# A change to a kernel

A Trainium2 kernel in Tile. Each change is traced through the code before it is run; then its result is given, and at the end why.

## The reference

~~~python
import numpy as np
import jax
import jax.numpy as jnp
def _softmax(x, axis=-1):
    return jax.nn.softmax(x, axis=axis)
def _gelu(x):
    return jax.nn.gelu(x, approximate=True)
def _silu(x):
    return jax.nn.silu(x)
def _sigmoid(x):
    return jax.nn.sigmoid(x)
def _layernorm(x, axis=-1, eps=1e-05):
    m = jnp.mean(x, axis=axis, keepdims=True)
    v = jnp.var(x, axis=axis, keepdims=True)
    return (x - m) / jnp.sqrt(v + eps)
def _scatter_add(tgt, idx, src, axis=0):
    return tgt.at[idx].add(src)
def _segment_sum(src, seg, n):
    return jax.ops.segment_sum(src, seg, n)
kernel_name = 'mk_recurrent_d1_jaxref_r4_cfdb0b'
def setup_inputs(seed: int=0):
    np.random.seed(seed)
    _w = jnp.asarray
    def _L0_attn_setup():
        import jax, jax.numpy as jnp
        import numpy as np
        B, T, D, H = (4, 512, 256, 16)
        HD = D // H
        def l2_norm(x, eps=1e-12):
            return x / jnp.maximum(jnp.linalg.norm(x, axis=-1, keepdims=True), eps)
        key = jax.random.key(seed)
        ks = jax.random.split(key, 11)
        std = 0.02
        w = lambda k, shape: jax.random.normal(k, shape, jnp.float32) * std
        return dict(x=jax.random.normal(ks[0], (B, T, D), jnp.float32), Wq=w(ks[1], (D, D)), Wk=w(ks[2], (D, D)), Wv=w(ks[3], (D, D)), Wgamma=w(ks[4], (D, H)), Wf1=w(ks[5], (D, HD)), Wf2=w(ks[6], (HD, D)), Wog1=w(ks[7], (D, HD)), Wog2=w(ks[8], (HD, D)), norm_w=jnp.ones((D,), jnp.float32), Wo=w(ks[9], (D, D)))
    _L0_attn_in = _L0_attn_setup()
    def _L0_ffn_setup():
        import jax, jax.numpy as jnp
        import numpy as np
        B, S, D = (2, 512, 256)
        E, K, DFF = (8, 2, 4 * 256)
        EPS_GATE = 1e-08
        EPS_LN = 1e-05
        key = jax.random.key(seed)
        ks = jax.random.split(key, 4)
        scaled = lambda k, shape, fan: jax.random.normal(k, shape, jnp.float32) / np.sqrt(fan).astype(np.float32)
        return {'x': jax.random.normal(ks[0], (B, S, D), jnp.float32), 'Wg': scaled(ks[1], (D, E), D), 'bg': jnp.zeros((E,), jnp.float32), 'W1': scaled(ks[2], (E, D, DFF), D), 'b1': jnp.zeros((E, DFF), jnp.float32), 'W2': scaled(ks[3], (E, DFF, D), DFF), 'b2': jnp.zeros((E, D), jnp.float32), 'gamma': jnp.ones((D,), jnp.float32), 'beta': jnp.zeros((D,), jnp.float32)}
    _L0_ffn_in = _L0_ffn_setup()
    _d = {'L0_attn_x': _L0_attn_in['x'], 'L0_attn_Wq': _L0_attn_in['Wq'], 'L0_attn_Wk': _L0_attn_in['Wk'], 'L0_attn_Wv': _L0_attn_in['Wv'], 'L0_attn_Wgamma': _L0_attn_in['Wgamma'], 'L0_attn_Wf1': _L0_attn_in['Wf1'], 'L0_attn_Wf2': _L0_attn_in['Wf2'], 'L0_attn_Wog1': _L0_attn_in['Wog1'], 'L0_attn_Wog2': _L0_attn_in['Wog2'], 'L0_attn_norm_w': _L0_attn_in['norm_w'], 'L0_attn_Wo': _L0_attn_in['Wo'], 'L0_ffn_Wg': _L0_ffn_in['Wg'], 'L0_ffn_bg': _L0_ffn_in['bg'], 'L0_ffn_W1': _L0_ffn_in['W1'], 'L0_ffn_b1': _L0_ffn_in['b1'], 'L0_ffn_W2': _L0_ffn_in['W2'], 'L0_ffn_b2': _L0_ffn_in['b2'], 'L0_ffn_gamma': _L0_ffn_in['gamma'], 'L0_ffn_beta': _L0_ffn_in['beta']}
    _x0 = _d['L0_attn_x']
    _d['L0_attn_x'] = jax.random.normal(jax.random.fold_in(jax.random.key(seed), 1), (8, 512, 256), dtype=_x0.dtype)
    del _x0
    return _d
def reference(L0_attn_x, L0_attn_Wq, L0_attn_Wk, L0_attn_Wv, L0_attn_Wgamma, L0_attn_Wf1, L0_attn_Wf2, L0_attn_Wog1, L0_attn_Wog2, L0_attn_norm_w, L0_attn_Wo, L0_ffn_Wg, L0_ffn_bg, L0_ffn_W1, L0_ffn_b1, L0_ffn_W2, L0_ffn_b2, L0_ffn_gamma, L0_ffn_beta):
    def _L0_attn_ref(x, Wq, Wk, Wv, Wgamma, Wf1, Wf2, Wog1, Wog2, norm_w, Wo):
        import jax, jax.numpy as jnp
        import numpy as np
        B, T, D, H = (4, 512, 256, 16)
        HD = D // H
        def l2_norm(x, eps=1e-12):
            return x / jnp.maximum(jnp.linalg.norm(x, axis=-1, keepdims=True), eps)
        b, n, d = x.shape
        q = jax.nn.silu(x @ Wq)
        k = jax.nn.silu(x @ Wk)
        v = x @ Wv
        log_f = jax.nn.log_sigmoid(x @ Wf1 @ Wf2)
        gamma = -jax.nn.sigmoid(x @ Wgamma)
        q = q.reshape(b, n, H, HD)
        k = l2_norm(k.reshape(b, n, H, HD))
        v = v.reshape(b, n, H, HD)
        gk = log_f.reshape(b, n, H, HD)
        a = k * gamma[..., None] * jnp.exp(gk)
        def step(S, inp):
            qt, kt, vt, at, gkt = inp
            S = S * jnp.exp(gkt)[..., None]
            sab = jnp.einsum('bhk,bhkv->bhv', at, S)
            S = S + kt[..., None] * (sab[..., None, :] + vt[..., None, :])
            ot = jnp.einsum('bhk,bhkv->bhv', qt, S)
            return (S, ot)
        seq = tuple((jnp.moveaxis(t, 1, 0) for t in (q, k, v, a, gk)))
        S0 = jnp.zeros((b, H, HD, HD), x.dtype)
        _, o = jax.lax.scan(step, S0, seq)
        o = jnp.moveaxis(o, 0, 1).reshape(b, n, d)
        o = o * jax.nn.sigmoid(x @ Wog1 @ Wog2)
        mu = o.mean(-1, keepdims=True)
        var = ((o - mu) ** 2).mean(-1, keepdims=True)
        o = (o - mu) * jax.lax.rsqrt(var + 1e-05) * norm_w
        return o @ Wo
    def _L0_ffn_ref(x, Wg, bg, W1, b1, W2, b2, gamma, beta):
        import jax, jax.numpy as jnp
        import numpy as np
        B, S, D = (2, 512, 256)
        E, K, DFF = (8, 2, 4 * 256)
        EPS_GATE = 1e-08
        EPS_LN = 1e-05
        b, s, d = x.shape
        xf = x.reshape(-1, d)
        T = xf.shape[0]
        num_experts = Wg.shape[1]
        logits = xf @ Wg + bg
        w = jax.nn.softmax(logits, axis=-1)
        top_w, top_idx = jax.lax.top_k(w, K)
        top_w = top_w / (top_w.sum(axis=-1, keepdims=True) + EPS_GATE)
        cw = jnp.zeros((T, num_experts), xf.dtype).at[jnp.arange(T)[:, None], top_idx].add(top_w)
        out = jnp.zeros_like(xf)
        for e in range(num_experts):
            h = jax.nn.gelu(xf @ W1[e] + b1[e], approximate=False)
            y = h @ W2[e] + b2[e]
            out = out + cw[:, e:e + 1] * y
        mu = out.mean(axis=-1, keepdims=True)
        var = out.var(axis=-1, keepdims=True)
        out = (out - mu) / jnp.sqrt(var + EPS_LN) * gamma + beta
        return out.reshape(b, s, d)
    x = L0_attn_x
    xn = _layernorm(x, axis=-1)
    s = _L0_attn_ref(xn, L0_attn_Wq, L0_attn_Wk, L0_attn_Wv, L0_attn_Wgamma, L0_attn_Wf1, L0_attn_Wf2, L0_attn_Wog1, L0_attn_Wog2, L0_attn_norm_w, L0_attn_Wo)
    g = _silu(_L0_ffn_ref(xn, L0_ffn_Wg, L0_ffn_bg, L0_ffn_W1, L0_ffn_b1, L0_ffn_W2, L0_ffn_b2, L0_ffn_gamma, L0_ffn_beta))
    x = x + s * g
    return x
_drawn_inputs = setup_inputs
def setup_inputs(seed=0):
    import zlib
    import numpy as np
    out = dict(_drawn_inputs(seed))
    spreads = {'L0_attn_norm_w': (1.0, 0.2),
     'L0_ffn_bg': (0.0, 0.1),
     'L0_ffn_b1': (0.0, 0.365),
     'L0_ffn_b2': (0.0, 0.1),
     'L0_ffn_gamma': (1.0, 0.2),
     'L0_ffn_beta': (0.0, 0.404)}
    factors = {'L0_attn_Wgamma': 8.0,
     'L0_attn_Wf1': 8.0,
     'L0_attn_Wf2': 8.0,
     'L0_attn_Wog1': 8.0,
     'L0_attn_Wog2': 8.0}
    for name, (base, spread) in spreads.items():
        noise = np.random.default_rng([zlib.crc32(name.encode()), seed]).standard_normal(out[name].shape)
        drawn = base * np.exp(spread * noise) if base else spread * noise
        out[name] = jnp.asarray(drawn.astype(out[name].dtype))
    for name, factor in factors.items():
        out[name] = (out[name] * factor).astype(out[name].dtype)
    return out
~~~

## The kernel

This version passes the check below. Parts that the changes do not touch are left out, as marked.

~~~python
from contextlib import ExitStack
import concourse.bass as bass
import concourse.tile as tile
from concourse import mybir
from concourse.masks import make_identity
from concourse._compat import with_exitstack
F32 = mybir.dt.float32
I32 = mybir.dt.int32
AF = mybir.ActivationFunctionType
ALU = mybir.AluOpType
AX = mybir.AxisListType
PSUM = bass.MemoryType.PSUM
DRAM = bass.MemoryType.DRAM
P = 128
NB = 64
CS = [16, 16, 16, 16, 16, 16, 16, 16]
HB = 4
TS = 256
# ... lines 19 to 42 left out
):
    nc = tc.nc
    B, T, D = x.shape
    H = Wgamma.shape[1]
    HD = D // H
    E, _, DFF = W1.shape
    KD = D // P
    NF = DFF // P
    NTB = T // NB
    NP = B * NB // P
    NT = NTB * NP
    HP = P // HD
    SB = HB * HD
    NSB = P // SB
    NX = 2 * NT * P // TS + E - 1
    assert B * H == P and KD == 2 and 2 * NB == P and B * NB == 512 and NP == 4
    assert len(CS) == NTB and NSB <= 4 and 2 * SB <= P
    const = ctx.enter_context(tc.tile_pool(name="const", bufs=1))
    dram = ctx.enter_context(tc.tile_pool(name="dram", bufs=1, space=DRAM))
    ps_c = ctx.enter_context(tc.tile_pool(name="ps_c", bufs=1, space=PSUM))
    ps_p = ctx.enter_context(tc.tile_pool(name="ps_p", bufs=4, space=PSUM))
# ... lines 64 to 77 left out
    nc.vector.tensor_reduce(
        heads,
        ident.rearrange("p (s h k) -> p h s k", h=HB, k=HD),
        AX.XY,
        ALU.add,
    )
    xs_dram = dram.tile([NX * TS, D], F32, name="xs_dram")
    y_dram = dram.tile([NX * TS, D], F32, name="y_dram")
    kqd_d, g_d, og_d, v_d, fq_d, pc_d, kt_d, ro_d, o_d = ([] for _ in range(9))
    for s, C in enumerate(CS):
        for to, shape, name in (
            (kqd_d, [3, P, HD, NB], "kqd"),
            (g_d, [P, NB], "g"),
            (og_d, [HD, B * NB], "og"),
            (v_d, [B // 2, NB, 2, D], "v"),
            (fq_d, [P, HD, 2 * NB], "fq"),
            (pc_d, [P, HD, NB // C], "pc"),
            (kt_d, [NB, P, HD], "kt"),
            (ro_d, [B // 2, NB // C, 2 * C, 2 * D], "ro"),
            (o_d, [P, NB, HD], "o"),
        ):
            to.append(dram.tile(shape, F32, name=f"{name}_{s}"))
    cw = const.tile([P, NT, E], F32, name="cw")
    share = const.tile([P, 2, NT], F32, name="share")
    slot = const.tile([P, 2, NT], I32, name="slot")
    owner = const.tile([P, NX], I32, name="owner")
    bias = const.tile([P, NX, NF], F32, name="bias")
    wo_sb = const.tile([P, KD, D], F32, name="wo_sb")
    wog2_sb = const.tile([HD, D], F32, name="wog2_sb")
    b2_sb = const.tile([E, D], F32, name="b2_sb")
# ... lines 108 to 114 stand in the diff
        return ap.rearrange("(c bb) t d -> bb t c d", bb=2)[bb, s * NB : (s + 1) * NB]
    prologue = ctx.enter_context(ExitStack())
    tokens = prologue.enter_context(tc.tile_pool(name="tokens", bufs=1, side="right"))
    xn = tokens.tile([P, NT, D], F32, name="xn")
    b1T = tokens.tile([P, E * NF], F32, name="b1T")
    projecting = ExitStack()
    setup = projecting.enter_context(tc.tile_pool(name="setup", bufs=2, side="right"))
    def load_weight(name, w, n):
# ... lines 123 to 132 stand in the diff
            nc.vector.bn_stats(st, xt[:, n])
            nc.vector.bn_aggr(mv[:, n], st)
        rstd = setup.tile([P, NP], F32, name="rstd")
        nc.scalar.activation(rstd, mv[:, :, 1], AF.Sqrt, bias=eps)
        nc.vector.reciprocal(rstd, rstd)
        for n in range(NP):
            nc.vector.tensor_scalar(
# ... lines 140 to 148 stand in the diff
        )
    wf2_sb = setup.tile([HD, D], F32, name="wf2_sb", bufs=1)
# ... lines 151 to 161 stand in the diff
            for n in range(NP):
                nc.tensor.transpose(
# ... lines 164 to 169 stand in the diff
                    pg[:, (s * NP + n) * E : (s * NP + n + 1) * E],
                    xT[:, j, n * P : (n + 1) * P],
                    wg_sb[:, j],
# ... lines 173 to 178 stand in the diff
                nc.tensor.matmul(
                    pp[: hi - lo], w[:, j, lo:hi], xT[:, j], start=(j == 0), stop=(j == KD - 1)
                )
            return pp
        def stage():
            return setup.tile([P, B * NB], F32, tag="stage", name="st_p", bufs=4)
        def spread(dst, piece, src):
            rows = dst.rearrange("(b h) k t -> h k b t", h=H)[piece * HP : (piece + 1) * HP]
            nc.sync.dma_start(
                rows.rearrange("h k b t -> (h k) b t"), src.rearrange("p (b t) -> p b t", b=B)
            )
        pfg = project_by(wfg_sb, 0, 64 + HD)
        f1 = setup.tile([HD, B * NB], F32, name="f1", bufs=1)
        nc.scalar.copy(f1, pfg[:HD])
        gs = setup.tile([64 + HD, B * NB], F32, name="gs", bufs=1)
        nc.scalar.activation(gs[32 : 32 + H], pfg[32 : 32 + H], AF.Sigmoid)
        nc.scalar.copy(gs[64:], pfg[64 : 64 + HD])
# ... lines 196 to 200 left out
        for i in range(KD):
# ... lines 202 to 206 left out
        for n, w in ((0, wk_sb), (1, wq_sb)):
            for i in range(KD):
# ... lines 209 to 212 left out
        for n in range(0, NP, 2):
            pv = bank("pv")
            for k in range(2):
                for j in range(KD):
                    nc.tensor.matmul(
                        pv[:, k * D : (k + 1) * D],
                        xT[:, j, (n + k) * P : (n + k + 1) * P],
                        wv_sb[:, j],
                        start=(j == 0),
                        stop=(j == KD - 1),
                    )
# ... lines 224 to 257 stand in the diff
        step = 1
        while step < NT:
            t = gp.tile(shape, F32, tag="sums", name="sums", bufs=2)
            nc.vector.tensor_copy(t[:, :step], sums[-1][:, :step])
            nc.vector.tensor_tensor(
                t[:, step:], sums[-1][:, step:], sums[-1][:, : NT - step], ALU.add
            )
            sums.append(t)
            step *= 2
        upto = sums[-1]
        before = gp.tile(shape, F32, name="before")
        nc.vector.tensor_tensor(before, upto, both, ALU.subtract)
        pr = ps_p.tile([P, 512], F32, tag="ps", name="pr")
        flat = "p n e -> p (n e)"
        nc.tensor.matmul(pr[:, : NT * E], ones, before.rearrange(flat), start=True, stop=False)
        nc.tensor.matmul(pr[:, : NT * E], upper, both.rearrange(flat), start=False, stop=True)
        pn = ps_p.tile([P, 512], F32, tag="ps", name="pn")
        nc.tensor.matmul(pn[:, :E], ones, upto[:, NT - 1], start=True, stop=True)
        full = gp.tile([P, E], F32, name="full")
        whole = gp.tile([P, E], I32, name="whole")
        nc.vector.tensor_scalar_add(full, pn[:, :E], float(TS - 1))
# ... lines 279 to 284 left out
        end = full
        step = 1
        while step < E:
            t = gp.tile([P, E], F32, tag="end", name="end", bufs=2)
            nc.vector.tensor_copy(t[:, :step], end[:, :step])
            nc.vector.tensor_tensor(t[:, step:], end[:, step:], end[:, : E - step], ALU.add)
            end = t
            step *= 2
        base = gp.tile([P, E], F32, name="base")
        nc.vector.tensor_tensor(base, end, full, ALU.subtract)
        row = gp.tile(shape, F32, name="row")
        nc.vector.tensor_tensor(
# ... lines 297 to 299 left out
            ALU.add,
        )
        rowf = gp.tile([P, 2, NT], F32, name="rowf")
        for i, hot in enumerate((hot1, hot2)):
            at = gp.tile(shape, F32, tag="sums", name="at", bufs=2)
            nc.vector.tensor_tensor(at, hot, row, ALU.mult)
            nc.vector.tensor_reduce(rowf[:, i], at, AX.X, ALU.add)
        nc.vector.tensor_copy(slot, rowf)
        first = gp.tile([P, NX], I32, name="first")
        nc.gpsimd.iota(first, [[TS, NX]], base=0, channel_multiplier=0)
        firstf = gp.tile([P, NX], F32, name="firstf")
        nc.vector.tensor_copy(firstf, first)
        tiles = [P, NX, E]
        past = gp.tile(tiles, F32, name="past")
        nc.vector.tensor_tensor(
            past,
            firstf.unsqueeze(2).to_broadcast(tiles),
            end.unsqueeze(1).to_broadcast(tiles),
            ALU.is_ge,
        )
        which = gp.tile([P, NX], F32, name="which")
        nc.vector.tensor_reduce(which, past, AX.X, ALU.add)
        nc.vector.tensor_scalar_min(which, which, float(E - 1))
        nc.vector.tensor_copy(owner, which)
        number = gp.tile([P, E], I32, name="number")
        nc.gpsimd.iota(number, [[1, E]], base=0, channel_multiplier=0)
        numberf = gp.tile([P, E], F32, name="numberf")
        nc.vector.tensor_copy(numberf, number)
        nc.vector.tensor_tensor(
            past,
            which.unsqueeze(2).to_broadcast(tiles),
            numberf.unsqueeze(1).to_broadcast(tiles),
            ALU.is_equal,
        )
        pick = [P, NX, NF, E]
        picked = gp.tile(pick, F32, name="picked")
        nc.vector.tensor_tensor(
            picked,
            past.unsqueeze(2).to_broadcast(pick),
            b1T.rearrange("p (e f) -> p f e", e=E).unsqueeze(1).to_broadcast(pick),
# ... lines 340 to 347 stand in the diff
            rank = gp.tile([P, E], F32, name="rank")
            for e in range(E):
                nc.gpsimd.memset(rank[:, e : e + 1], float(E - e))
            lg = gp.tile(shape, F32, name="lg")
            nc.vector.tensor_tensor(
                lg,
                pg[:, : NT * E].rearrange("p (n e) -> p n e", e=E),
                bg_sb.unsqueeze(1).to_broadcast(shape),
                ALU.add,
            )
            m = gp.tile([P, NT], F32, name="m")
            nc.vector.tensor_reduce(m, lg, AX.X, ALU.max)
            nc.vector.tensor_tensor(lg, lg, wide(m), ALU.subtract)
            w = gp.tile(shape, F32, name="w")
            nc.scalar.activation(w, lg, AF.Exp)
            tot = gp.tile([P, NT], F32, name="tot")
            nc.vector.tensor_reduce(tot, w, AX.X, ALU.add)
            nc.vector.reciprocal(tot, tot)
            nc.vector.tensor_tensor(w, w, wide(tot), ALU.mult)
            def first_of_largest(v, name):
                top = gp.tile([P, NT], F32, name=f"top{name}")
                nc.vector.tensor_reduce(top, v, AX.X, ALU.max)
                hot = gp.tile(shape, F32, name=f"hot{name}")
                nc.vector.tensor_tensor(hot, v, wide(top), ALU.is_equal)
                nc.vector.tensor_tensor(
                    hot, hot, rank.unsqueeze(1).to_broadcast(shape), ALU.mult
                )
                first = gp.tile([P, NT], F32, name=f"first{name}")
                nc.vector.tensor_reduce(first, hot, AX.X, ALU.max)
                nc.vector.tensor_tensor(hot, hot, wide(first), ALU.is_equal)
                return top, hot
            top1, hot1 = first_of_largest(w, "1")
            rest = gp.tile(shape, F32, name="rest")
            nc.vector.scalar_tensor_tensor(rest, hot1, -2.0, w, ALU.mult, ALU.add)
            top2, hot2 = first_of_largest(rest, "2")
            nc.vector.tensor_tensor(cw, hot1, hot2, ALU.add)
            route(gp, wide, hot1, hot2, cw)
            den = gp.tile([P, NT], F32, name="den")
            nc.vector.tensor_tensor(den, top1, top2, ALU.add)
            nc.vector.tensor_scalar_add(den, den, 1e-8)
            nc.vector.reciprocal(den, den)
            nc.vector.tensor_tensor(share[:, 0], top1, den, ALU.mult)
            nc.vector.tensor_tensor(share[:, 1], top2, den, ALU.mult)
            nc.vector.tensor_tensor(cw, cw, w, ALU.mult)
            nc.vector.tensor_tensor(cw, cw, wide(den), ALU.mult)
    def scatter():
        for n in range(NT):
            for i in range(2):
                ins = nc.gpsimd.indirect_dma_start(
                    out=xs_dram[:, :],
                    out_offset=bass.IndirectOffsetOnAxis(ap=slot[:, i, n : n + 1], axis=0),
                    in_=xn[:, n],
                    in_offset=None,
                )
                tc.declare_no_dep(
                    ins.ins, group="scatter", reason="no two tokens have the same row"
                )
                tc.add_to_no_dep_group("scatter", ins.ins)
    def fine(s):
# ... lines 407 to 420 stand in the diff
            for m in shape:
                size *= m
            axes = "abcd"[: len(shape)]
# ... lines 424 to 467 stand in the diff
            fq_d[s].rearrange("(g h) k x -> (h k) g x", h=HP),
# ... lines 469 to 477 stand in the diff
                    Z[:, :, :i, C:],
                    Z[:, :, :i, C:],
                    step[:, 2, i].unsqueeze(2).to_broadcast([P, n, i, HD]),
                    ALU.mult,
                )
                pr = scratch([n, i, HD])
                nc.vector.tensor_tensor(
                    pr,
                    Z[:, :, :i, C:],
                    step[:, 0, i].unsqueeze(2).to_broadcast([P, n, i, HD]),
                    ALU.mult,
                )
                nc.vector.tensor_reduce(A[:, :, i, :i], pr, AX.X, ALU.add)
            pr = scratch([n, i + 1, HD])
            nc.vector.tensor_tensor(
                pr,
                Z[:, :, : i + 1, C:],
                step[:, 1, i].unsqueeze(2).to_broadcast([P, n, i + 1, HD]),
# ... lines 496 to 502 stand in the diff
            nc.vector.tensor_tensor(
                pr,
                Z[:, :, l, l:].unsqueeze(2).to_broadcast([P, n, l, w]),
                A[:, :, l, :l].unsqueeze(3).to_broadcast([P, n, l, w]),
# ... lines 507 to 540 stand in the diff
                        VZ[lo : lo + C],
                        v_d[s][q, at].rearrange("(c i) b d -> i c (b d)", i=C),
                    )
                    nc.sync.dma_start(
                        KT[lo : lo + C],
# ... lines 546 to 555 stand in the diff
                            S[lo : lo + SB, q, m],
                            start=True,
# ... lines 558 to 564 stand in the diff
                ro.rearrange(shape, m=4, v=SB),
                p1.rearrange("p b m v -> p m b v"),
                VZ[:, c % GC].rearrange(shape, m=4, v=SB),
# ... lines 568 to 579 stand in the diff
                                p4[b * SB : (b + 1) * SB, q, m],
                                KT[32 * q : 32 * q + C, c % GC, lo : lo + SB],
                                ro[32 * q : 32 * q + C, lo : lo + SB],
# ... lines 583 to 590 stand in the diff
                        S.rearrange(flat)[:, :, at],
                        p4.rearrange(flat)[:, :, at],
                        heads[:, h : h + 1],
                        dec.rearrange(flat)[:, :, at],
                        ALU.mult,
                        ALU.add,
                    )
                state[0] = S
            if c % 2 == 1:
                for q in range(4):
                    nc.sync.dma_start(
                        ro_d[s][q, c - 1 : c + 1].rearrange("c r d -> r c d"),
                        RO[32 * q : 32 * q + 2 * C],
                    )
            yield
# ... lines 606 to 612 stand in the diff
                ro_d[s][q].rearrange("c r (p v) -> p (c r) v", v=HD),
            )
# ... lines 615 to 621 stand in the diff
                Z[:, :, j, j:C].unsqueeze(3).to_broadcast(shape),
                ro[:, :, j].unsqueeze(2).to_broadcast(shape),
                ALU.mult,
            )
            o = ro[:, :, C + j :]
            nc.vector.tensor_tensor(o, o, pr, ALU.add)
            yield
        nc.sync.dma_start(
# ... lines 630 to 638 stand in the diff
        for s in range(NTB):
            FA, PcF, Z = made
            n = NB // CS[s]
            beside, total = [], 0
            if last is not None:
                beside.append(output(s - 1, last))
                total += output_steps(s - 1)
            if s + 1 < NTB:
                beside.append(fine(s + 1))
# ... lines 648 to 654 stand in the diff
                        done += 1
                    except StopIteration as e:
                        made = e.value
# ... lines 658 to 664 stand in the diff
        nc.sync.dma_start(
            w1, W1[bass.ds(e, 1)].rearrange("o (j p) f -> p (o j) f", p=P)
        )
        w2 = mp.tile([P, NF, D], F32, name="w2")
        nc.sync.dma_start(
            w2, W2[bass.ds(e, 1)].rearrange("o (f p) d -> p (o f) d", p=P)
        )
        xs = mp.tile([P, TS // P, D], F32, name="xs")
        nc.sync.dma_start(
            xs, xs_dram[t * TS : (t + 1) * TS].rearrange("(n p) d -> p n d", p=P)
        )
        return w1, w2, xs
    def ffn_tile(mp, t, w1, w2, xs):
        pt = bank("pt").rearrange("p (j t) -> p j t", j=KD)
        for j in range(KD):
# ... lines 680 to 683 left out
        xT = mp.tile([P, KD, TS], F32, name="xT_s")
        nc.scalar.copy(xT, pt)
        yield
        h = mp.tile([P, NF, TS], F32, name="h")
        for f in range(0, NF, 2):
            ph = bank("ph").rearrange("p (k t) -> p k t", k=2)
            for k in range(2):
                for j in range(KD):
                    nc.tensor.matmul(
                        ph[:, k],
                        w1[:, j, (f + k) * P : (f + k + 1) * P],
                        xT[:, j],
                        start=(j == 0),
                        stop=(j == KD - 1),
# ... lines 698 to 701 left out
            yield
        py = bank("py").rearrange("p (n d) -> p n d", d=D)
        for n in range(TS // P):
            for f in range(NF):
                nc.tensor.matmul(
# ... lines 707 to 710 left out
                    stop=(f == NF - 1),
                )
            yield
        y = mp.tile([P, TS // P, D], F32, name="y", bufs=1)
        nc.scalar.copy(y, py)
        nc.sync.dma_start(
            y_dram[t * TS : (t + 1) * TS].rearrange("(n p) d -> p n d", p=P), y
        )
        yield
    def combine(fp, s):
        g = fp.tile([P, NP, D], F32, tag=f"gate{s}", name="gate", bufs=1)
        mv = fp.tile([P, NP, 2], F32, name="mv_g")
        for i in range(NP):
# ... lines 724 to 730 stand in the diff
            ys = []
            for k in range(2):
                y = fp.tile([P, D], F32, name=f"y{k}", bufs=2)
                nc.gpsimd.indirect_dma_start(
                    out=y,
                    out_offset=None,
# ... lines 737 to 739 left out
                ys.append(y)
            nc.vector.scalar_tensor_tensor(
                g[:, i], ys[0], share[:, 0, n : n + 1], pb2[:, :D], ALU.mult, ALU.add
            )
            nc.vector.scalar_tensor_tensor(
                g[:, i], ys[1], share[:, 1, n : n + 1], g[:, i], ALU.mult, ALU.add
            )
            st = fp.tile([P, 6], F32, name="st_g", bufs=4)
            nc.vector.bn_stats(st, g[:, i])
            nc.vector.bn_aggr(mv[:, i], st)
        rstd = fp.tile([P, NP], F32, name="rstd_g")
        nc.scalar.activation(rstd, mv[:, :, 1], AF.Sqrt, bias=eps)
        nc.vector.reciprocal(rstd, rstd)
        for i in range(NP):
            nc.vector.tensor_scalar(
                g[:, i], g[:, i], mv[:, i, 0:1], rstd[:, i : i + 1], ALU.subtract, ALU.mult
            )
        wide = [P, NP, D]
        nc.vector.tensor_tensor(g, g, gam_sb.unsqueeze(1).to_broadcast(wide), ALU.mult)
        nc.vector.tensor_tensor(g, g, bet_sb.unsqueeze(1).to_broadcast(wide), ALU.add)
        nc.scalar.activation(g, g, AF.Silu)
        return g
    def finish(fp, s, g):
        xt = fp.tile([P, NP, D], F32, name="xt_f")
        for bb in range(2):
            nc.sync.dma_start(xt[bb * NB : (bb + 1) * NB], rows_of(x, s, bb))
        og1 = fp.tile([HD, B * NB], F32, name="og1", bufs=1)
        nc.sync.dma_start(og1, og_d[s])
        o = fp.tile([P, NP, H, HD], F32, name="o_f")
        for b in range(B):
            lo = (b % 2) * NB
            nc.sync.dma_start(
                o[lo : lo + NB, b // 2], o_d[s][b * H : (b + 1) * H].rearrange("h t v -> t h v")
            )
        o = o.rearrange("p n h v -> p n (h v)")
        mv = fp.tile([P, NP, 2], F32, name="mv_f")
        for i in range(0, NP, 2):
            p2 = bank("p2").rearrange("p (n d) -> p n d", n=2)
            for k in range(2):
# ... lines 779 to 785 stand in the diff
                st = fp.tile([P, 6], F32, name="st_f", bufs=4)
                nc.vector.bn_stats(st, o[:, i + k])
                nc.vector.bn_aggr(mv[:, i + k], st)
        rstd = fp.tile([P, NP], F32, name="rstd_f")
        nc.scalar.activation(rstd, mv[:, :, 1], AF.Sqrt, bias=eps)
        nc.vector.reciprocal(rstd, rstd)
        for i in range(NP):
            nc.vector.tensor_scalar(
                o[:, i], o[:, i], mv[:, i, 0:1], rstd[:, i : i + 1], ALU.subtract, ALU.mult
            )
        for i in range(0, NP, 2):
            pz = bank("pz").rearrange("p (n j t) -> p n j t", n=2, j=KD)
            for k in range(2):
                for j in range(KD):
                    nc.tensor.transpose(pz[:, k, j], o[:, i + k, j * P : (j + 1) * P], ident)
            zT = fp.tile([P, 2, KD, P], F32, name="zT", bufs=1)
            nc.scalar.copy(zT, pz)
            po = bank("po").rearrange("p (n d) -> p n d", n=2)
            for k in range(2):
                for j in range(KD):
                    nc.tensor.matmul(
# ... lines 807 to 846 stand in the diff
    'L0_ffn_bg', 'L0_ffn_W1', 'L0_ffn_b1', 'L0_ffn_W2', 'L0_ffn_b2', 'L0_ffn_gamma', 'L0_ffn_beta',
]
_OUTS = [((8, 512, 256), 'float32')]
def kernel(**inputs):
    import numpy as _np
# ... lines 852 to 857 left out
    for name in _INS:
        a = _np.ascontiguousarray(inputs[name])
        arrays[f"in_{name}_dram"] = a
        args.append(nc.dram_tensor(f"in_{name}_dram", a.shape, _mybir.dt.from_np(a.dtype), kind="ExternalInput").ap())
    for i, (shape, dtype) in enumerate(_OUTS):
        dt = _mybir.dt.from_np(_np.dtype(dtype))
        args.append(nc.dram_tensor(f"out_{i}_dram", shape, dt, kind="ExternalOutput").ap())
# ... lines 865 to 869 left out
~~~

## The check

Each version is built for the chip and then run in the instruction-level simulator with its race detector on. The run must end, and the outputs must be finite and agree with the reference within bounds. A version can fail by a data race, a semaphore race, a deadlock, NaN or inf, wrong values, a read of memory that it has not written, or a refusal by the build. The simulator fills memory that was never written with NaN and refuses most reads of bytes that still belong to an earlier tile. Tile gives a tile its slot at its first write; tiles of one tag take their slots in the order in which the code first writes them, while other ready work may be reordered; a deadlock over slots is found when the kernel is built.

## Change 1, to the kernel above

~~~diff
--- before.py
+++ after.py
@@ -108,7 +108,7 @@
     gam_sb = const.tile([P, D], F32, name="gam_sb")
     bet_sb = const.tile([P, D], F32, name="bet_sb")
     bg_sb = const.tile([P, E], F32, name="bg_sb")
-    sp = ctx.enter_context(tc.tile_pool(name="scan", bufs=2))
+    sp = ctx.enter_context(tc.tile_pool(name="inner", bufs=2))
     PC = ps_c.tile([P, 4, 4, P], F32, name="PC")
     nc.vector.memset(PC, 0.0)
     def rows_of(ap, s, bb):
@@ -123,10 +123,13 @@
         t = setup.tile([P, KD, n], F32, name=name, bufs=1)
         nc.sync.dma_start(t, w.rearrange("(j p) n -> p j n", p=P))
         return t
+    def load_tokens(s):
+        for bb in range(2):
+            nc.sync.dma_start(
+                xn[bb * NB : (bb + 1) * NB, s * NP : (s + 1) * NP], rows_of(x, s, bb)
+            )
     def norm(s):
         xt = xn[:, s * NP : (s + 1) * NP]
-        for bb in range(2):
-            nc.sync.dma_start(xt[bb * NB : (bb + 1) * NB], rows_of(x, s, bb))
         mv = setup.tile([P, NP, 2], F32, name="mv")
         for n in range(NP):
             st = setup.tile([P, 6], F32, name="st", bufs=4)
@@ -140,9 +143,9 @@
                 xt[:, n], xt[:, n], mv[:, n, 0:1], rstd[:, n : n + 1],
                 ALU.subtract, ALU.mult,
             )
-    norm(0)
     wfg_sb = setup.tile([P, KD, 64 + HD], F32, name="wfg_sb", bufs=1)
     nc.gpsimd.memset(wfg_sb, 0.0)
+    load_tokens(0)
     for lo, w in ((0, Wf1), (32, Wgamma), (64, Wog1)):
         nc.sync.dma_start(
             wfg_sb[:, :, lo : lo + HD], w.rearrange("(j p) n -> p j n", p=P)
@@ -151,11 +154,16 @@
     nc.sync.dma_start(wf2_sb, Wf2)
     wk_sb = load_weight("wk_sb", Wk, D)
     wq_sb = load_weight("wq_sb", Wq, D)
+    wg_sb = load_weight("wg_sb", Wg, E)
+    load_tokens(1)
     wv_sb = load_weight("wv_sb", Wv, D)
-    wg_sb = load_weight("wg_sb", Wg, E)
+    for s in range(2, NTB):
+        load_tokens(s)
     nc.sync.dma_start(bg_sb, bg.partition_broadcast(P))
+    b1r = setup.tile([E * NF, P], F32, name="b1r", bufs=1)
+    nc.sync.dma_start(b1r, b1.rearrange("e (f p) -> (e f) p", p=P))
     pg = bank("pg")
-    def project(s):
+    def transposed(s):
         xT = setup.tile([P, KD, B * NB], F32, name="xT")
         for j in range(KD):
             pt = bank("pt")
@@ -164,6 +172,8 @@
                     pt[:, n * P : (n + 1) * P], xn[:, s * NP + n, j * P : (j + 1) * P], ident
                 )
             nc.scalar.copy(xT[:, j], pt)
+        return xT
+    def logits(s, xT):
         for n in range(NP):
             for j in range(KD):
                 nc.tensor.matmul(
@@ -173,6 +183,7 @@
                     start=(j == 0),
                     stop=(j == KD - 1),
                 )
+    def project(s, xT):
         def project_by(w, lo, hi):
             pp = bank("pp")
             for j in range(KD):
@@ -224,34 +235,19 @@
             st = stage()
             nc.scalar.copy(st, pv)
             for bb in range(2):
-                nc.sync.dma_start(
+                nc.scalar.dma_start(
                     v_d[s][n : n + 2, :, bb].rearrange("c t d -> t c d"),
                     st[bb * NB : (bb + 1) * NB].rearrange("p (c d) -> p c d", c=2),
                 )
-    project(0)
-    for s in range(1, NTB):
+    for s in range(NTB):
         norm(s)
-        project(s)
-    zero = setup.tile([P, 2 * D], F32, name="zero", bufs=1)
-    nc.gpsimd.memset(zero, 0.0)
-    rows = xs_dram.rearrange("(n p r) d -> n p (r d)", p=P, r=2)
-    for i in range(NX):
-        nc.sync.dma_start(rows[i], zero)
-    b1r = setup.tile([E * NF, P], F32, name="b1r", bufs=1)
-    nc.sync.dma_start(b1r, b1.rearrange("e (f p) -> (e f) p", p=P))
+        xT = transposed(s)
+        logits(s, xT)
+        if s == 0:
+            project(s, xT)
     pb = bank("pb")
     nc.tensor.transpose(pb[:, : E * NF], b1r, ident[: E * NF, : E * NF])
     nc.vector.tensor_copy(b1T, pb[:, : E * NF])
-    nc.sync.dma_start(wog2_sb, Wog2)
-    nc.sync.dma_start(b2_sb, b2)
-    nc.sync.dma_start(gam_sb, gamma.partition_broadcast(P))
-    nc.sync.dma_start(bet_sb, beta.partition_broadcast(P))
-    nc.sync.dma_start(wo_sb, Wo.rearrange("(j p) n -> p j n", p=P))
-    nw_sb = setup.tile([P, KD], F32, name="nw_sb", bufs=1)
-    for j in range(KD):
-        nc.sync.dma_start(nw_sb[:, j : j + 1], norm_w[j * P : (j + 1) * P].unsqueeze(1))
-    for j in range(KD):
-        nc.vector.tensor_scalar_mul(wo_sb[:, j], wo_sb[:, j], nw_sb[:, j : j + 1])
     def route(gp, wide, hot1, hot2, both):
         shape = [P, NT, E]
         sums = [both]
@@ -340,8 +336,8 @@
             ALU.mult,
         )
         nc.vector.tensor_reduce(bias, picked, AX.X, ALU.add)
-    def gate(pg):
-        with tc.tile_pool(name="gate", bufs=1, side="right") as gp:
+    def gate(gp, pg):
+        if True:
             shape = [P, NT, E]
             def wide(t):
                 return t.unsqueeze(2).to_broadcast(shape)
@@ -407,14 +403,18 @@
         C = CS[s]
         n = NB // C
         W = C + HD
-        raw = sp.tile([P, 3, HD, NB], F32, name="raw", bufs=1)
+        raw = sp.tile([P, 3, HD, NB], F32, tag="raw", name="raw", bufs=1)
         nc.sync.dma_start(
             raw.rearrange("p n k t -> p n (k t)"), kqd_d[s].rearrange("n p k t -> p n (k t)")
         )
         g = sp.tile([P, NB], F32, name="g")
         nc.sync.dma_start(g, g_d[s])
-        k, d = raw[:, 0], raw[:, 2]
-        pk = "p k t -> p t k"
+        yield True
+        X = sp.tile([P, 3, NB, HD], F32, name="X", bufs=1)
+        for m in range(3):
+            nc.scalar.copy(X[:, m], raw[:, m].rearrange("p k t -> p t k"))
+        yield True
+        k, d = X[:, 0], X[:, 2]
         def scratch(shape):
             t = sp.tile([P, 32 * NB], F32, tag="scratch", name="scratch", bufs=1)
             size = 1
@@ -424,44 +424,48 @@
             return t[:, :size].rearrange(
                 f"p ({' '.join(axes)}) -> p {' '.join(axes)}", **dict(zip(axes, shape))
             )
-        sq = scratch([HD, NB])
-        nc.scalar.activation(sq, k, AF.Square)
+        sq = scratch([NB, HD])
+        nc.vector.tensor_tensor(sq, k, k, ALU.mult)
         rn = sp.tile([P, NB], F32, name="rn")
-        nc.vector.tensor_reduce(rn, sq.rearrange(pk), AX.X, ALU.add)
+        nc.vector.tensor_reduce(rn, sq, AX.X, ALU.add)
         nc.vector.tensor_scalar_max(rn, rn, 1e-24)
         nc.scalar.activation(rn, rn, AF.Sqrt)
+        dc = d.rearrange("p (c i) k -> p c i k", i=C)
+        dec = sp.tile([P, n, C, HD], F32, name="dec", bufs=1)
+        nc.vector.tensor_copy(dec[:, :, 0], dc[:, :, 0])
+        for i in range(1, C):
+            nc.vector.tensor_tensor(dec[:, :, i], dec[:, :, i - 1], dc[:, :, i], ALU.mult)
         nc.vector.reciprocal(rn, rn)
+        yield True
         Z = sp.tile([P, n, C, W], F32, name="Z")
+        tk = [P, NB, HD]
         nc.vector.tensor_tensor(
             Z.rearrange("p c j w -> p (c j) w")[:, :, C:],
-            k.rearrange(pk),
-            rn.unsqueeze(2).to_broadcast([P, NB, HD]),
+            k,
+            rn.unsqueeze(2).to_broadcast(tk),
             ALU.mult,
         )
-        yield
         nc.vector.scalar_tensor_tensor(g, g, -1.0, rn, ALU.mult, ALU.mult)
-        nc.vector.tensor_tensor(k, k, g.unsqueeze(1).to_broadcast([P, HD, NB]), ALU.mult)
+        nc.vector.tensor_tensor(k, k, g.unsqueeze(2).to_broadcast(tk), ALU.mult)
         nc.vector.tensor_tensor(k, k, d, ALU.mult)
-        yield
-        dc = d.rearrange("p k (c i) -> p k c i", i=C)
-        dec = sp.tile([P, HD, n, C], F32, name="dec", bufs=1)
-        nc.vector.tensor_copy(dec[:, :, :, 0], dc[:, :, :, 0])
-        for i in range(1, C):
-            nc.vector.tensor_tensor(dec[:, :, :, i], dec[:, :, :, i - 1], dc[:, :, :, i], ALU.mult)
+        yield True
         pcs = sp.tile([P, HD, n], F32, name="pcs")
-        nc.vector.tensor_copy(pcs, dec[:, :, :, C - 1])
+        nc.vector.tensor_copy(pcs.rearrange("p k c -> p c k"), dec[:, :, C - 1])
         nc.sync.dma_start(pc_d[s], pcs)
-        yield
-        fq = sp.tile([P, HD * n, 2, C], F32, name="fq", bufs=1)
+        aq = scratch([2, NB, HD])
         nc.vector.tensor_tensor(
-            fq.rearrange("p x a i -> p a x i"),
-            raw[:, 0:2].rearrange("p a k (c i) -> p a (k c) i", i=C),
-            dec.rearrange("p k c i -> p (k c) i")
-            .unsqueeze(1)
-            .to_broadcast([P, 2, HD * n, C]),
+            aq.rearrange("p a t k -> p a (t k)"),
+            X[:, 0:2].rearrange("p a t k -> p a (t k)"),
+            dec.rearrange("p c i k -> p (c i k)").unsqueeze(1).to_broadcast([P, 2, HD * NB]),
             ALU.mult,
         )
-        nc.sync.dma_start(fq_d[s], fq.rearrange("p (k c) a i -> p k (c a i)", k=HD))
+        fq = sp.tile([P, HD, n, 2, C], F32, tag="raw", name="fq", bufs=1)
+        for m in range(2):
+            nc.scalar.copy(
+                fq[:, :, :, m].rearrange("p k c i -> p c i k"),
+                aq[:, m].rearrange("p (c i) k -> p c i k", i=C),
+            )
+        nc.sync.dma_start(fq_d[s], fq.rearrange("p k c a i -> p k (c a i)"))
         FA = sp.tile([P, 2 * B, n, 2 * C], F32, name="FA")
         nc.sync.dma_start(
             FA.rearrange("p g c i -> p g (c i)"),
@@ -469,9 +473,9 @@
         )
         PcF = sp.tile([P, 2 * B, n], F32, name="PcF")
         nc.sync.dma_start(PcF, pc_d[s].rearrange("(g h) k c -> (h k) g c", h=HP))
-        yield
+        yield True
         A = sp.tile([P, n, C, C], F32, name="A", bufs=1)
-        step = raw.rearrange("p n k (c i) -> p n i c k", i=C)
+        step = X.rearrange("p n (c i) k -> p n i c k", i=C)
         for i in range(C):
             if i:
                 nc.vector.tensor_tensor(
@@ -496,7 +500,7 @@
                 ALU.mult,
             )
             nc.vector.tensor_reduce(Z[:, :, : i + 1, i], pr, AX.X, ALU.add)
-            yield
+            yield True
         for l in range(C - 1, 0, -1):
             w = W - l
             pr = scratch([n, l, w])
@@ -507,34 +511,36 @@
                 ALU.mult,
             )
             nc.vector.tensor_tensor(Z[:, :, :l, l:], Z[:, :, :l, l:], pr, ALU.add)
-            yield
+            yield True
         nc.sync.dma_start(
             kt_d[s].rearrange("t p k -> p t k"), Z.rearrange("p c j w -> p (c j) w")[:, :, C:]
         )
-        yield
+        yield True
         return FA, PcF, Z
     def fine_steps(s):
         return 5 + 2 * CS[s]
-    S = sp.tile([P, 4, 4, SB], F32, name="S")
-    nc.vector.memset(S, 0.0)
-    state = [S]
     GC = 4
-    vz = []
-    for i in range(2):
-        t = sp.tile([P, GC, 2 * D], F32, name=f"vz{i}", bufs=1)
-        nc.gpsimd.memset(t, 0.0)
-        vz.append(t)
-    loads = [0]
+    state, vz, cp, loads = [], [], [], [0]
+    def open_chain(pool):
+        cp.append(pool)
+        S = pool.tile([P, 4, 4, SB], F32, name="S")
+        nc.vector.memset(S, 0.0)
+        state.append(S)
+        for i in range(2):
+            t = pool.tile([P, GC, 2 * D], F32, name=f"vz{i}", bufs=1)
+            nc.gpsimd.memset(t, 0.0)
+            vz.append(t)
     def chain(s, FA, PcF):
         C = CS[s]
         n = NB // C
         p1 = PC[:, :NSB, :, P // 2 : P // 2 + SB]
         p4 = PC[:, :, :, :SB]
+        flat = "p q m v -> p (q m) v"
         for c in range(n):
             if c % GC == 0:
                 VZ = vz[loads[0] % 2]
                 loads[0] += 1
-                KT = sp.tile([P, GC, 2 * D], F32, name="KT")
+                KT = cp[0].tile([P, GC, 2 * D], F32, name="KT")
                 for q in range(4):
                     lo, at = 32 * q, slice(c * C, (c + GC) * C)
                     nc.sync.dma_start(
@@ -546,10 +552,10 @@
                         kt_d[s][at, 32 * q : 32 * q + 32].rearrange("(c i) p k -> i c (p k)", i=C),
                     )
             S = state[0]
-            for q in range(4):
-                for b in range(NSB):
-                    lo = b * SB
-                    for m in range(4):
+            for m in range(4):
+                for q in range(4):
+                    for b in range(NSB):
+                        lo = b * SB
                         nc.tensor.matmul(
                             p1[32 * q : 32 * q + 2 * C, b, m],
                             FA[lo : lo + SB, 4 * q + m, c],
@@ -558,7 +564,7 @@
                             stop=True,
                         )
             if c % 2 == 0:
-                RO = sp.tile([P, 2, 2 * D], F32, name="RO")
+                RO = cp[0].tile([P, 2, 2 * D], F32, name="RO")
             ro = RO[:, c % 2]
             shape = "p (m b v) -> p m b v"
             nc.vector.tensor_tensor(
@@ -568,12 +574,15 @@
                 ALU.add,
             )
             if not (s == NTB - 1 and c == n - 1):
-                dec = sp.tile([P, 4, 4, SB], F32, name="sdec", bufs=1)
-                for q in range(4):
-                    for m in range(4):
-                        nc.scalar.mul(dec[:, q, m], S[:, q, m], PcF[:, 4 * q + m, c : c + 1])
-                for q in range(4):
-                    for m in range(4):
+                dec = cp[0].tile([P, 4, 4, SB], F32, name="sdec", bufs=1)
+                nc.gpsimd.tensor_tensor(
+                    dec.rearrange(flat),
+                    S.rearrange(flat),
+                    PcF[:, :, c].unsqueeze(2).to_broadcast([P, 16, SB]),
+                    ALU.mult,
+                )
+                for m in range(4):
+                    for q in range(4):
                         for b in range(NSB):
                             lo = m * P + b * SB
                             nc.tensor.matmul(
@@ -583,8 +592,7 @@
                                 start=True,
                                 stop=True,
                             )
-                S = sp.tile([P, 4, 4, SB], F32, name="S")
-                flat = "p q m v -> p (q m) v"
+                S = cp[0].tile([P, 4, 4, SB], F32, name="S")
                 for h in range(HB):
                     at = slice(h * HD, (h + 1) * HD)
                     nc.vector.scalar_tensor_tensor(
@@ -606,7 +614,7 @@
     def output(s, Z):
         C = CS[s]
         n = NB // C
-        ro = sp.tile([P, n, 2 * C, HD], F32, name="ro", bufs=1)
+        ro = cp[0].tile([P, n, 2 * C, HD], F32, name="ro", bufs=1)
         for q in range(4):
             nc.sync.dma_start(
                 ro[32 * q : 32 * q + 32].rearrange("p c r v -> p (c r) v"),
@@ -615,7 +623,7 @@
         yield
         for j in range(C):
             shape = [P, n, C - j, HD]
-            pr = sp.tile([P, NB * HD], F32, tag="scratch_o", name="scratch_o", bufs=1)
+            pr = cp[0].tile([P, NB * HD], F32, tag="scratch_o", name="scratch_o", bufs=1)
             pr = pr[:, : n * (C - j) * HD].rearrange("p (c i v) -> p c i v", c=n, v=HD)
             nc.vector.tensor_tensor(
                 pr,
@@ -630,9 +638,11 @@
             o_d[s].rearrange("p (c i) v -> p c (i v)", i=C),
             ro[:, :, C:].rearrange("p c i v -> p c (i v)"),
         )
+        written.append(s)
         yield
     def output_steps(s):
         return CS[s] + 2
+    written = []
     def scan():
         made = yield from fine(0)
         last = None
@@ -648,7 +658,7 @@
                 total += fine_steps(s + 1)
             done = 0
             for c, _ in enumerate(chain(s, FA, PcF)):
-                yield
+                yield s
                 while beside and (done < total * (c + 1) / n or c == n - 1):
                     try:
                         next(beside[0])
@@ -658,7 +668,7 @@
                         beside.pop(0)
             last = Z
         for _ in output(NTB - 1, last):
-            pass
+            yield NTB
     def load_tile(mp, t):
         e = nc.sync.value_load(owner[0:1, t : t + 1], min_val=0, max_val=E - 1)
         w1 = mp.tile([P, KD, DFF], F32, name="w1")
@@ -724,7 +734,7 @@
             n = s * NP + i
             pc = bank("pc")
             nc.tensor.transpose(pc[:E, :P], cw[:, n, :], ident)
-            cwT = fp.tile([E, P], F32, name="cwT")
+            cwT = fp.tile([E, P], F32, name="cwT", bufs=1)
             nc.scalar.copy(cwT, pc[:E, :P])
             pb2 = bank("pb2")
             nc.tensor.matmul(pb2[:, :D], cwT, b2_sb, start=True, stop=True)
@@ -779,7 +789,7 @@
                 nc.tensor.matmul(
                     p2[:, k], og1[:, (i + k) * P : (i + k + 1) * P], wog2_sb, start=True, stop=True
                 )
-            sg = fp.tile([P, 2, D], F32, name="sg")
+            sg = fp.tile([P, 2, D], F32, name="sg", bufs=1)
             nc.scalar.activation(sg, p2, AF.Sigmoid)
             nc.vector.tensor_tensor(o[:, i : i + 2], o[:, i : i + 2], sg, ALU.mult)
             for k in range(2):
@@ -807,40 +817,63 @@
                         po[:, k], zT[:, k, j], wo_sb[:, j], start=(j == 0), stop=(j == KD - 1)
                     )
             nc.vector.tensor_tensor(g[:, i : i + 2], po, g[:, i : i + 2], ALU.mult)
+            yield
         nc.vector.tensor_tensor(xt, xt, g, ALU.add)
         for bb in range(2):
             nc.sync.dma_start(rows_of(out, s, bb), xt[bb * NB : (bb + 1) * NB])
+    with tc.tile_pool(name="gate", bufs=1) as gp:
+        gate(gp, pg)
+    scatter()
+    steps = scan()
+    total = fine_steps(0) + sum(NB // C for C in CS)
+    done = 0
+    for s in range(1, NTB):
+        project(s, transposed(s))
+        while done < fine_steps(0) * s / (NTB - 1):
+            next(steps, None)
+            done += 1
+    nc.sync.dma_start(wog2_sb, Wog2)
+    nc.sync.dma_start(b2_sb, b2)
+    nc.sync.dma_start(gam_sb, gamma.partition_broadcast(P))
+    nc.sync.dma_start(bet_sb, beta.partition_broadcast(P))
+    nc.sync.dma_start(wo_sb, Wo.rearrange("(j p) n -> p j n", p=P))
+    nw_sb = setup.tile([P, KD], F32, name="nw_sb", bufs=1)
+    for j in range(KD):
+        nc.sync.dma_start(nw_sb[:, j : j + 1], norm_w[j * P : (j + 1) * P].unsqueeze(1))
+    for j in range(KD):
+        nc.vector.tensor_scalar_mul(wo_sb[:, j], wo_sb[:, j], nw_sb[:, j : j + 1])
     projecting.close()
-    gate(pg)
-    scatter()
     prologue.close()
     def experts(mp):
         ahead = load_tile(mp, 0)
         for t in range(NX):
             now, ahead = ahead, load_tile(mp, t + 1) if t + 1 < NX else None
             yield from ffn_tile(mp, t, *now)
-    steps = scan()
-    total = fine_steps(0) + sum(NB // C for C in CS)
+    open_chain(ctx.enter_context(tc.tile_pool(name="chain", bufs=2)))
     with tc.tile_pool(name="moe", bufs=2, side="right") as mp:
-        done, due = 0, 0.0
-        for _ in range(fine_steps(0)):
-            next(steps, None)
-            done += 1
-        per_piece = (total - done) / (NX * 8 * 1.1)
+        due = 0.0
+        per_piece = (total - done) / (NX * 8) * 0.72
+        first = done
         for _ in experts(mp):
             due += per_piece
-            while done - fine_steps(0) < due:
+            while done - first < due:
                 next(steps, None)
                 done += 1
     with tc.tile_pool(name="fin", bufs=2, side="right") as fp:
         gates = []
+        ended = 0
+        pieces = None
         for s in range(NTB):
             gates.append(combine(fp, s))
             next(steps, None)
-        for _ in steps:
-            pass
-        for s in range(NTB):
-            finish(fp, s, gates[s])
+        going = True
+        while ended < NTB:
+            if going:
+                going = next(steps, None) is not None
+            if ended < len(written) or not going:
+                pieces = pieces or finish(fp, ended, gates[ended])
+                if next(pieces, "end") == "end":
+                    pieces, ended = None, ended + 1
 _INS = [
     'L0_attn_x', 'L0_attn_Wq', 'L0_attn_Wk', 'L0_attn_Wv', 'L0_attn_Wgamma', 'L0_attn_Wf1',
     'L0_attn_Wf2', 'L0_attn_Wog1', 'L0_attn_Wog2', 'L0_attn_norm_w', 'L0_attn_Wo', 'L0_ffn_Wg',
~~~

### Trace

1. The diff, in order.
   - The pool "scan" becomes "inner".
   - Token loads move out of `norm` into `load_tokens`, and `wg_sb` and `b1r` load earlier.
   - `project` splits into `transposed`, `logits` and `project`. The `v_d` store moves to the scalar queue.
   - The setup loop runs norm, transpose and logits for all s, but projects only s = 0.
   - The `zero` tile and its `NX` stores into `xs_dram` are deleted. The `wog2_sb`, `b2_sb`, gamma, beta, `wo_sb` and `nw_sb` loads move later.
   - `gate` takes a pool from its caller.
   - `fine` copies `raw` into `X` [P,3,NB,HD], turns `dec` to [P,n,C,HD], and gives `fq` the tag "raw".
   - Chain tiles move to a pool `cp[0]`; matmul loops go m-first; the `sdec` product moves to GpSimd.
   - `written` is added, `finish` becomes a generator, `cwT` and `sg` get `bufs=1`, and the driver is reordered.

2. Token loads. Does every read of `xn` have a writer? `load_tokens(0)`, `load_tokens(1)` and `range(2, NTB)` cover s = 0..7. With bb = 0,1 they fill partitions 0–63 and 64–127 of slots 4s..4s+3. `norm(s)` comes after all of them in the code, so each read has its writer.

3. Projection split. `pg` collects columns (4s+n)·8 for s = 0..7, which is 256 columns, before `gate(gp, pg)`. `b1T` is written from `b1r` before `route` reads it. `project(s, transposed(s))` for s = 1..7 still reads normalized `xn`, and `prologue.close()` follows those calls. `logits` takes the `xT` of the same trip.

4. Removed zeroing: `for i in range(NX): nc.sync.dma_start(rows[i], zero)`. Who writes `xs_dram` now?
   - B = 8, NB = 64, so NP = 4; NTB = 8, so NT = 32. `NX = 2 * NT * P // TS + E - 1` = 8192/256 + 7 = 39.
   - `xs_dram` has 39·256 = 9984 rows. `scatter()` runs 32·2 indirect stores of 128 rows each: 8192 rows, and "no two tokens have the same row".
   - So 1792 rows have no writer, whatever the routing. The deleted loop covered 39·128·2 = 9984 rows, all of them.
   - None of the added lines writes `xs_dram`. `y_dram` is a separate tile.

5. Are those rows read? `load_tile(mp, t)` runs for t = 0..38 and copies `xs_dram[t * TS : (t + 1) * TS]` whole.
   - The first trip covers rows 0..255. They are padded only if expert 0 gets fewer than 256 tokens.
   - A middle trip reads padding wherever an expert's count is not a multiple of 256; `full` starts from count + 255 to round up.
   - The last trips hold rows beyond `end` of the last expert, or a partly filled last block. Over 39 tiles every row is read once, so all 1792 unwritten rows are read. No routing avoids it.
   - `value_load(owner...)` picks only the weights; it skips no tile.

6. Could the unused rows be harmless because `combine` gathers only by `slot`? Their final `y` rows are never gathered. But the rows that `load_tile` reads hold the simulator's NaN fill. The read itself is already of unwritten memory. If the transpose is computed as `in.T @ identity`, as the Trainium skill's TensorE page puts it, the contraction runs over tokens and a NaN row could also reach good rows. That is not needed for the finding.

7. `fine`. `raw` and `fq` share one slot with `bufs=1`. The copies to `X` are the last reads of `raw`, and `fq` is first written after `aq`, so the slot is free by then. `fq` is 16·4·2·16·4 = 8192 bytes in a 12288-byte slot. `aq` needs 2·64·16 = 2048 elements, exactly `32 * NB`. `dec` flattens as (c i k), the same order as (t k) in `X`. `pcs` gets `dec[:, :, C - 1]`. `step` over `X` yields a, q, d as before.

8. Chain. `PcF[:, :, c]` has index 4q+m, as does `flat`. GpSimd reads `S`, `PcF` and writes `dec`, all SBUF, so its lack of PSUM access does not bite. In `p1`, row tile b writes bank b; in `p4`, row tile q writes bank q. The m-first order keeps each phase's row tiles in separate banks, and `p4` needs `ro`, which waits on `p1`.

9. Driver counts. `fine(0)` yields 5 + 16 + 15 + 1 = 37, equal to `fine_steps(0)`. The projection loop makes 37 calls and stops at the last yield, so `chain` begins only after `open_chain` has filled `state` and `vz`. In the last stage `next(steps, None) is not None` treats a yielded 0 as going. `finish` starts on s only once `written` has it, after the store to `o_d[s]`.

10. Space in the expert stage, in bytes. Inner: 75776. Chain: 65536. Moe: 59392. Total 200704, leaving about 12,100 of about 212,800 for const. Visible const tiles come to roughly 10 KiB, but lines 64 to 77 are left out, so the total cannot be closed and no refusal follows.

11. Forecast. The certain fault is the read of 1792 never-written rows of `xs_dram` by `load_tile`, met on every schedule. NaN from there is its consequence, so the read is ranked first and NaN second; the tight space total stays only a possibility.

Verdict before the run: it reads memory that it has not written, or goes out of bounds (chance of passing: 6 in 100).

### Result

The version produced NaN or inf.

~~~text
NonfiniteError: xs_dram_79 has 60160 nan elements, 91.796875%
~~~

## Trying a fix

Steps 4 and 5 found this fault. The message's 60160 NaN elements of `xs_dram_79` are 91.796875% of 65536, one `TS` by `D` block: 235 of 256 rows. The repair restores the stores of `zero` ahead of `scatter()`, which still runs early.

~~~diff
--- before.py
+++ after.py
@@ -246,4 +246,9 @@
         if s == 0:
             project(s, xT)
+    zero = setup.tile([P, 2 * D], F32, name="zero", bufs=1)
+    nc.gpsimd.memset(zero, 0.0)
+    rows = xs_dram.rearrange("(n p r) d -> n p (r d)", p=P, r=2)
+    for i in range(NX):
+        nc.sync.dma_start(rows[i], zero)
     pb = bank("pb")
     nc.tensor.transpose(pb[:, : E * NF], b1r, ident[: E * NF, : E * NF])
~~~

The 39 stores write all 9984 rows before `scatter()` in program order, so each scatter waits for them and padding reads as zero. The cost is 2048 bytes per partition in `setup`, now alive beside `inner` and `gate`; printed tiles suggest ample room, though left-out lines prevent an exact total. The reordered chain and the final loop have not been tested past this point, so a hidden race or wrong value remains the smaller risk. Chance of passing: 87 in 100.

The patched version passed the check.

The pass confirms that unwritten rows were what stopped the run, and the patch cures this: padding now reads as zero. Neither version was run on a chip, so what the unpatched version would do there, without the simulator's fill, stays open. It gives up the deletion of the zero stores, and `scatter()` waits for them again. They could also stand earlier, just before `pg = bank("pg")`. The forecast's estimate of room partly rested on left-out lines.

## Why change 1 failed

Memory that a kernel did not write has no defined value, and the simulator fills it with NaN. The code gives the row counts, and the check's description gives the fill. Before the change, the stores of `zero` covered every row ahead of the scatter.

Whether a chip would be harmed is unclear. `slot` does not gather padding rows of `y_dram`, and finite leftovers would do nothing. If the transpose is a product with `ident`, leftover NaN or inf bits might reach good tokens.

The trace in hindsight. The failure and its cause were forecast rightly, but not its kind. Steps 4 and 5 decided it, and their counts hold.

Step 11 is false in "the read is ranked first and NaN second": the check reported NaN elements in the buffer itself, with no refusal of the read before it. Recounted, the 37 yields of `fine(0)` in step 9 and the 200704 bytes in step 10 hold.

Step 10 rested on left-out lines for the const pool. The patched version adds only the zeroing, so its pass settles the space doubt for the build and, in the simulator, bears out the checks of steps 7 to 9.

To carry over. When a change moves or deletes the initial fill of a buffer that the later stores fill only in part, count the rows written against the rows that later loads read. Where the simulator fills unwritten memory with NaN, as here, padding that is loaded can fail the check even if its results are never gathered.
